# A change to a kernel

A Trainium2 kernel in raw Bass for eight cores. Each change is traced through the code before it is run; then its result is given, and at the end why.

## The inputs

From the reference program:

~~~python
kernel_name = 'mk_vit_tower_cls_d4_tok_img1024_r4_60f518'
~~~

The reference program's inputs, by name, type and shape, before any split over the cores:

~~~text
x: float32 [4, 5, 128, 128]
cls_tok: float32 [1, 1, 256]
L0_tok_W: float32 [320, 256]
L0_tok_gamma: float32 [256]
L0_attn_WQ: float32 [1024, 256]
L0_attn_bQ: float32 [1024]
L0_attn_WK: float32 [1024, 256]
L0_attn_bK: float32 [1024]
L0_attn_WV: float32 [1024, 256]
L0_attn_bV: float32 [1024]
L0_attn_WO: float32 [256, 1024]
L0_attn_bO: float32 [256]
L0_attn_Wg: float32 [1024, 256]
L0_attn_bg: float32 [1024]
L0_attn_alpha_logit: float32 [16, 64]
L0_attn_ln_gamma: float32 [256]
L0_attn_ln_beta: float32 [256]
L0_ffn_w1_shared: float32 [256, 1024]
L0_ffn_w2_shared: float32 [1024, 256]
L0_ffn_w1_routed: float32 [8, 256, 1024]
L0_ffn_w2_routed: float32 [8, 1024, 256]
L0_ffn_w_router: float32 [256, 8]
L1_attn_W_qkv: float32 [3072, 256]
L1_attn_b_qkv: float32 [3072]
L1_attn_W_o: float32 [256, 1024]
L1_attn_b_o: float32 [256]
L1_ffn_Wg: float32 [16, 256]
L1_ffn_W1: float32 [16, 256, 256]
L1_ffn_b1: float32 [16, 256]
L1_ffn_W2: float32 [16, 256, 256]
L1_ffn_b2: float32 [16, 256]
L1_ffn_W3: float32 [16, 256, 256]
L1_ffn_b3: float32 [16, 256]
L2_attn_Wq: float32 [256, 256]
L2_attn_Wk: float32 [256, 256]
L2_attn_Wv: float32 [256, 256]
L2_ffn_classifier_weight: float32 [40, 256]
L2_ffn_e_score_correction_bias: float32 [40]
L2_ffn_gate_up_proj: float32 [40, 256, 256]
L2_ffn_down_proj: float32 [32, 256, 128]
L3_attn_W_in: float32 [256, 1024]
L3_attn_W_delta: float32 [512, 512]
L3_attn_b_delta: float32 [512]
L3_attn_W_B: float32 [512, 16]
L3_attn_W_C: float32 [512, 16]
L3_attn_A_log: float32 [512, 16]
L3_attn_D_param: float32 [512]
L3_attn_W_out: float32 [512, 256]
L3_ffn_gate_w: float32 [8, 256]
L3_ffn_gate_b: float32 [8]
L3_ffn_w1: float32 [8, 1024, 256]
L3_ffn_b1: float32 [8, 1024]
L3_ffn_w2: float32 [8, 256, 1024]
L3_ffn_b2: float32 [8, 256]
~~~

## The kernel

This version passes the check below. Parts that the changes do not touch are left out, as marked.

~~~python
from contextlib import ExitStack
import numpy as np
import concourse.bass as bass
from concourse import mybir
P = 128
D = 256
C = D // P
CORES = 8
B = 4
N = 257
T = N + 1
OWN = 130
# ... lines 13 to 22 left out
H4 = 4
QUADS = 4
HP = 8
A0_W = 4 * C * P + D + 4 + P
A1_W = 3 * C * P + D + 3 + P
# ... lines 28 to 38 stand in the diff
        self.dn_parts = 1 if gated else self.groups
        self.bank_slots = 4 if width <= OWN else 2
        self.route_bank = 4 if gated else 6
# ... lines 42 to 51 stand in the diff
        table[n] = (at, at + w)
        at += w
    return table, at
CONSTS, CONST_W = columns(("ident", P), ("mean", P), ("headones", P), ("expo", NEXP), ("expo_r", NEXP), ("causal", SCW),
                          ("hide_key", 2 * P), ("hide_query", 2 * P), ("unpad", 2 * 64), ("block16", QUADS * 16), ("k_one", 1), ("first", C * OWN), ("carry", 1), ("late", 1))
# ... lines 57 to 59 left out
LOADS = [("a0", n, A0_W) for n in range(HP)] + FFNS[0].loads()
# ... lines 61 to 63 left out
PLACE = {(what, which): k for k, (what, which, _) in enumerate(LOADS)}
# ... lines 65 to 70 left out
def build(nc, dram, out):
    f32 = mybir.dt.float32
    fr = mybir.dt.float32r
# ... lines 74 to 76 left out
    AX = mybir.AxisListType
    ctx = ExitStack()
    with ctx:
        def sb(name, shape, dtype=f32):
            return ctx.enter_context(nc.sbuf_tensor(name, shape, dtype))
        sems = {}
        def sem(name):
            if name not in sems:
                assert len(sems) < 157, sorted(sems)
                sems[name] = ctx.enter_context(nc.semaphore(name))
            return sems[name]
        HT = sb("HT", [P, C, T])
        HO = sb("HO", [P, C, OWN])
        XN = sb("XN", [P, C, T])
        XN2 = sb("XN2", [P, C, T])
        XC = sb("XC", [P, C, T])
# ... lines 93 to 102 left out
        cwt = sb("cwt", [P, T])
        ring = sb("ring", [P, RING, RING_W])
        region = (nc.sbuf_base + 31) // 32 * 32
        class Arena:
            def __init__(self, at):
                self.at = at
            def take(self, name, *shape, dtype=f32, rows=P):
                t = nc.alloc_sbuf_tensor_at(name, [P] + list(shape), dtype, offset=region + 4 * self.at)
                self.at += (int(np.prod(shape)) + 7) // 8 * 8
                assert region + 4 * self.at <= nc.sbuf_usable_end, (name, self.at)
                return t[tuple([slice(0, rows)] + [slice(None)] * len(shape))]
        ps = ctx.enter_context(nc.psum_tensor("ps", [P, 8, BANK], f32))
        def const(name):
            a, b = CONSTS[name]
            return consts[:, a:b]
# ... lines 118 to 123 left out
        def over(row, n):
            return row.unsqueeze(1).broadcast_to([row.shape[0], n, row.shape[1]])
        def raw(what, which=0):
            k = PLACE[what, which]
            return ring[:, k % RING, 0:LOADS[k][2]]
        def loaded(eng, what, which=0):
# ... lines 130 to 133 left out
        def keep_clock(pe, n, x=ident, bank=7):
            for _ in range(n):
                pe.matmul(ps[:, bank, 0:P], x, x, start=True, stop=True)
        class Norm:
            count = high_count = 0
            def __init__(self, src, dst, ready, w=T, scale=1.0, eps=0, gamma=None, hi=None):
                self.src, self.dst, self.ready, self.parts = src, dst, ready, list(enumerate(parts(w)))
                self.scale, self.eps, self.gamma, self.hi = scale, eps, gamma, hi
                self.n, self.first_high = Norm.count + 1, Norm.high_count + 1
                Norm.count += len(self.parts)
                Norm.high_count += len(self.parts) * (hi is not None)
            def done(self, i=-1):
                return sem("ln_out"), self.n + i % len(self.parts)
# ... lines 147 to 196 left out
        def split3(pe, out, w, x, first, last):
            for n, (i, j) in enumerate(((0, 0), (0, 1), (1, 0))):
                mm = pe.matmul(out, w[i], x[j], start=(first and n == 0), stop=(last and n == 2))
            return mm
# ... lines 201 to 210 left out
        ar = Arena(floor)
# ... lines 212 to 247 left out
        ar = Arena(floor)
# ... lines 249 to 266 left out
        def a0_pe(pe):
# ... lines 268 to 270 left out
            def project(n):
# ... lines 272 to 300 left out
            def scores(n):
                pe.wait_ge(sem("a0_prep"), n + 1)
                pe.wait_ge(sem("a0_prepg"), n + 1)
                def block(r0, r1, c0, lhs, rhs):
                    for h in range(2):
                        rows = slice(64 * h, 64 * h + 64)
# ... lines 307 to 324 left out
            def mix(n):
                pe.wait_ge(sem("pair_vsb"), n + 1)
                if n == HP - 1:
                    keep_clock(pe, 10)
                pe.wait_ge(sem("pair_added"), n + 1)
                pe.matmul(ps[:, 3, 0:1], const("headones"), lastp[:, n % 2:n % 2 + 1], start=True, stop=True).then_inc(sem("a0_last"), 1)
                for h in range(2):
                    pe.wait_ge(sem("a0_at"), 2 * n + h + 1)
                    o, v = ps[64 * h:64 * h + 64, 6, :], vt0[n % 2][:, :, 64 * h:64 * h + 64]
                    pe.matmul(o[:, 0:N], v[:, 0, :], at0[h][:, 0:SC0], start=True, stop=False)
                    mm = pe.matmul(o[:, P:N], v[:, 1, :], at0[h][:, SC0:SCW], start=False, stop=True)
                mm.then_inc(sem("pair_o"), 1)
# ... lines 337 to 510 left out
        class Layer:
            steps = preset = 0
            all = []
            def __init__(self, f, src, ready):
# ... lines 515 to 526 left out
                self.cw_dram = nc.dram_tensor(f"{self.p}_rows", (f.rows, w), f32, kind="Internal").ap()
                self.slots = f.ahead + 1
                self.place(Arena(floor))
            def sem(self, n):
                return sem(f"ff_{n}")
# ... lines 532 to 542 left out
            def wait(self, eng, n, v):
                if v > 0:
                    eng.wait_ge(*self.at(n, v))
            def done(self):
                return self.at("added", self.total("added"))
# ... lines 548 to 552 left out
            def logits_pe(self, pe):
                f = self.f
                pe.wait_ge(sem("wr_in"), 16)
                pe.wait_ge(*self.norm.done())
                for j, t0 in enumerate(self.tiles):
                    for k in range(C):
                        mm = pe.matmul(ps[:, f.route_bank, j * 40:j * 40 + f.experts], XN[:, k, t0:t0 + P], self.wr[:, k, :], start=(k == 0), stop=(k == C - 1))
                mm.then_inc(self.sem("logits"), 1)
            def turn(self, pe):
                self.wait(pe, "cw", 1)
# ... lines 563 to 575 stand in the diff
                        self.wait(eng, f"rows{i}", 16)
                        return tile[:, u - a, :]
            def hidden(self, pe, u, g):
                f, w = self.f, self.f.width
                if f.split:
                    self.wait(pe, "wu", f.groups * u + g + 1)
# ... lines 582 to 613 left out
            def high_up(self, act, u, g):
                src, load = self.src("up", u)
                loaded(act, *load)
                if u >= self.slots:
                    self.wait(act, "hps", self.f.groups * (u - self.slots) + g + 1)
                act.copy(self.up_piece(self.wu[u % self.slots][0], g), self.up_piece(src, g)).then_inc(self.sem("wuhi"), 1)
            def low_up(self, dve, u, g):
                src, _ = self.src("up", u)
                hi, lo = (self.up_piece(x, g) for x in self.wu[u % self.slots])
                self.wait(dve, "wuhi", u * self.f.groups + g + 1)
                dve.tensor_tensor(lo, self.up_piece(src, g), hi.bitcast(f32), ALU.subtract).then_inc(self.sem("wu"), 1)
            def high_dn(self, act, u, g):
# ... lines 626 to 628 left out
                self.wait(act, "out", u + 1 - len(self.wd))
                act.copy(self.dn_piece(self.wd[s][0], g), self.dn_piece(src, g)).then_inc(self.sem("wdhi"), 1)
            def low_dn(self, dve, u, g):
                src, _ = self.src("dn", u)
                hi, lo = (self.dn_piece(x, g) for x in self.wd[u % len(self.wd)])
                self.wait(dve, "wdhi", u * self.f.dn_parts + g + 1)
                dve.tensor_tensor(lo, self.dn_piece(src, g), hi.bitcast(f32), ALU.subtract).then_inc(self.sem("wd"), 1)
# ... lines 636 to 663 left out
            def top(self, dve, k, e, v, r):
# ... lines 665 to 678 left out
            def route_act(self, act):
# ... lines 680 to 683 left out
                if self.p == "f1":
                    self.wait(act, "logits", 1)
                    act.activation(self.lg[:, :, 0:e], self.logits(), ACT.Exp, scale=-1.0).then_inc(self.sem("prob"), 1)
            def route_dve(self, dve):
# ... lines 688 to 690 left out
                scale = spread(red[:, 2, :], e)
                chosen, value = r[:, :, 0:e], v[:, :, 0:e]
                self.wait(dve, "logits", 1)
                if self.p in ("f0", "f2"):
                    yield from st(dve, dve.tensor_reduce(red[:, 0, :], logits, AX.X, ALU.max))
                    dve.tensor_tensor(self.lg[:, :, 0:e], logits, spread(red[:, 0, :], e), ALU.subtract).then_inc(self.sem("shifted"), 1)
# ... lines 697 to 699 left out
                if self.p == "f0":
# ... lines 701 to 705 left out
                    last = dve.tensor_tensor(x[:, :, 1:e + 1], x[:, :, 1:e + 1], scale, ALU.mult)
                if self.p == "f1":
# ... lines 708 to 718 left out
                    last = dve.scalar_tensor_tensor(x[:, :, 0:e], x[:, :, 0:e], 2.5, scale, ALU.mult, ALU.mult)
# ... lines 720 to 728 left out
                if self.p == "f3":
                    yield from st(dve, dve.tensor_tensor(value, logits, over(vec("gate_b"), nt), ALU.add))
                    yield from self.top(dve, 1, e, v, r)
                    last = dve.tensor_tensor(x[:, :, 0:e], chosen, value, ALU.not_equal)
                last.then_inc(self.sem("cw"), 1)
            def turned(self, dve):
                f = self.f
                self.wait(dve, "cwps", 1)
                dve.tensor_copy(self.cwt, ps[0:f.rows, f.route_bank + 1, 0:f.width]).then_inc(self.sem("cwt"), 1)
        class Gated(Layer):
            def place(self, ar):
# ... lines 740 to 774 stand in the diff
                            self.wait(pe, "sig", G - 2)
                            self.wait(pe, "raw", G - 2)
                            self.hidden(pe, s, g).then_inc(self.sem("hps"), 1)
                        if (s, g) == self.turn_at:
# ... lines 779 to 782 left out
            def output(self, pe, o):
                f, w = self.f, self.f.width
                self.wait(pe, "wd", o + 1)
                self.wait(pe, "hid", o + 1)
                if o == 0:
                    self.wait(pe, "cwt", 1)
                if self.p == "f1" and o == 0:
                    for d in range(C):
                        pe.matmul(ps[:, 4 + d, 0:w], vec("f1_b2")[0:16, d * P:(d + 1) * P], self.cwt, start=True, stop=False)
# ... lines 792 to 798 stand in the diff
                f, w = self.f, self.f.width
# ... lines 800 to 813 stand in the diff
                            self.wait(act, "raw", G - 1)
                            bias = vec("f1_b1")[:, s * f.mt + g:s * f.mt + g + 1] if self.p == "f1" else 0.0
# ... lines 816 to 846 stand in the diff
                            self.wait(dve, "hid", s - len(self.prod) + 1)
                            x, q = self.bank(G, 1), self.prod[s % len(self.prod)][:, g, :]
                            if self.p == "f1":
                                ins = dve.scalar_tensor_tensor(q, x, vec("f1_b3")[:, s * f.mt + g:s * f.mt + g + 1], self.sig[G % 2], ALU.add, ALU.mult)
# ... lines 851 to 883 stand in the diff
                al = Arena(weights_at)
                if f.split:
                    self.wu, self.wd = ([[al.take(f"{p}{n}{s}{x}", 2048, dtype=fr) for x in ("hi", "lo")] for s in range(2)] for n in ("wu", "wd"))
                    self.hid = [[ar.take(f"{p}hid{s}{x}", f.mt, w, dtype=fr) for x in ("hi", "lo")] for s in (1, 0)][::-1]
# ... lines 888 to 895 left out
            def bank(self, G, i):
# ... lines 897 to 907 left out
            def pe(self, pe):
                f, w = self.f, self.f.width
                self.norm.pe(pe)
                pe.wait_ge(*(self.norm.high() if f.split else self.norm.done()))
                def unit_hidden(u):
                    for g in range(f.groups):
                        G = u * f.groups + g
# ... lines 915 to 918 left out
                def outputs(u):
                    bank = self.out_bank(u)
                    if u == 1:
                        self.wait(pe, "cwt", 1)
                    self.wait(pe, "taken", u - 1)
                    if not f.split:
                        loaded(pe, "f3_dn", u)
                    for d in range(C):
                        if u == 0 and d == 1:
                            self.turn(pe)
                        for m in range(f.mt):
                            col, first, last = m * D + d * P, m == 0, m == f.mt - 1
                            out = ps[:, bank + d, 0:w]
                            if d == 0 and m % 2 == 0:
                                G = u * f.groups + m // 2 + 1
                                if f.split:
                                    self.wait(pe, "wd", G)
                                    self.wait(pe, "hid", G)
# ... lines 937 to 950 left out
            def act(self, act):
# ... lines 952 to 955 left out
                for u in range(f.units):
                    for g in range(f.groups):
                        G = u * f.groups + g
                        self.wait(act, "hps", G + 1)
                        if f.split:
                            self.wait(act, "hid", G - 2)
                            act.activation(self.raw[G % 3], self.bank_pair(G), ACT.Silu).then_inc(self.sem("sig"), 1)
                        else:
                            self.wait(act, "out", u - 1)
                            for i in range(2):
                                m = 2 * g + i
                                ins = act.activation(self.hid[u % 2][0][:, m, :], self.bank(G, i), ACT.Relu,
                                                     bias=vec("f3_b1")[:, u * f.mt + m:u * f.mt + m + 1])
                            ins.then_inc(self.sem("sig"), 1)
                        if f.split and u + 1 < f.units:
# ... lines 971 to 980 stand in the diff
            def dve(self, dve):
                f, w = self.f, self.f.width
                self.tokens_dve(dve)
                route = self.route_dve(dve)
# ... lines 985 to 987 left out
                def scale(u):
# ... lines 989 to 997 left out
                    ins.then_inc(self.sem("taken"), 1)
                    if u == f.units - 1:
                        self.wait(dve, "taken", u + 1)
                        self.wait(dve, "added", u)
                        dve.tensor_tensor(self.h[:, :, 0:w], self.h[:, :, 0:w], o, ALU.add).then_inc(self.sem("added"), 1)
                for u in range(f.units):
# ... lines 1004 to 1007 left out
                    for g in range(f.groups):
                        G = u * f.groups + g
                        hid = self.hid[u % 2]
                        if f.split:
# ... lines 1012 to 1014 left out
                            hi, lo = (x[:, 2 * g:2 * g + 2, :] for x in hid)
                            dve.tensor_copy(hi, r).then_inc(self.sem("hi"), 1)
# ... lines 1017 to 1023 left out
                        if f.split:
                            self.low_dn(dve, u, g)
                            self.wait(dve, "hi", G + 1)
                            dve.tensor_tensor(lo, r, hi.bitcast(f32), ALU.subtract).then_inc(self.sem("hid"), 1)
# ... lines 1028 to 1035 left out
            def pool(self, pool):
                w = self.f.width
                for u in range(self.f.units - 1):
                    self.wait(pool, "added", u)
                    self.wait(pool, "taken", u + 1)
                    pool.tensor_tensor(self.h[:, :, 0:w], self.h[:, :, 0:w], self.scaled[u % 2], ALU.add).then_inc(self.sem("added"), 1)
        f0 = Plain(FFNS[0], HT, h_a0)
        n1 = Norm(HT, XN2, f0.done(), scale=1.0 + RMS_EPS, eps=2, hi=xs[0])
        ar = Arena(attn)
# ... lines 1045 to 1054 left out
        def a1_pe(pe):
            n1.pe(pe)
            pe.wait_ge(*n1.high())
            def project(n):
# ... lines 1059 to 1085 left out
            def mix(n):
                pe.wait_ge(sem("pair_added"), HP + 1 + n + 1)
                if n == HP - 1:
                    keep_clock(pe, 7)
                pe.wait_ge(sem("a1_vs"), n + 1)
                for h in range(2):
                    o = ps[64 * h:64 * h + 64, 6, :]
                    pe.matmul(o[:, 0:N], vs1[:, 0, 64 * h:64 * h + 64], at1[h][:, 0:SC0], start=True, stop=False)
                    mm = pe.matmul(o[:, P:N], vs1[:, 1, 64 * h:64 * h + 64], at1[h][:, SC0:SCW], start=False, stop=True)
                mm.then_inc(sem("pair_o"), 1)
# ... lines 1096 to 1113 left out
        def a1_act(act):
# ... lines 1115 to 1119 left out
            def take(n):
                w = raw("a1", n)
                act.wait_ge(sem("a1_proj"), n + 1)
                act.activation(q1[n % 2], ps[:, 0, 0:N], ACT.Identity, bias=w[:, 1024:1025])
                act.activation(k1[n % 2], ps[:, 1, 0:N], ACT.Identity, bias=w[:, 1025:1026]).then_inc(sem("pair_qk"), 1)
            def exps(n):
                for h in range(2):
                    act.wait_ge(sem("a1_max"), 2 * n + h + 1)
                    for i, (a, b, c) in enumerate(((0, SC0, 0), (SC0, SCW, T))):
                        e = act.activation(at1[h][:, a:b], ps[:, 4 + h, c:c + b - a], ACT.Exp, bias=nmax1[:, h, i:i + 1], accum_out=sum1[:, h, i:i + 1])
                    e.then_inc(sem("a1_exp"), 1)
# ... lines 1131 to 1145 left out
        def a1_dve(dve):
# ... lines 1147 to 1169 left out
            def hide(n):
                dve.wait_ge(sem("pair_s"), 2 * HP + 2 * n + 2)
                for h in range(2):
                    dve.tensor_reduce(nmax1[:, h, 0:1], ps[:, 4 + h, 0:SC0], AX.X, ALU.max, negate=True)
                    dve.tensor_reduce(nmax1[:, h, 1:2], ps[:, 4 + h, T:T + SC1], AX.X, ALU.max, negate=True).then_inc(sem("a1_max"), 1)
            def values(n):
                dve.wait_ge(sem("pair_vsb"), HP + n + 1)
                dve.wait_ge(sem("a1_exp"), 2 * n + 2)
                dve.reciprocal(rs1, sum1).then_inc(sem("a1_rs"), 1)
# ... lines 1179 to 1183 left out
            def take(n):
                dve.wait_ge(sem("pair_o"), HP + n + 1)
                dve.tensor_copy(og1[:, 0:N - 1], ps[:, 6, 0:N - 1])
                dve.tensor_tensor(og1[:, N - 1:N], ps[:, 6, N - 1:N], vl1[:, n % 2:n % 2 + 1], ALU.add).then_inc(sem("pair_og"), 1)
# ... lines 1188 to 1210 left out
        f1 = Gated(FFNS[1], HT, h_a1)
        n2 = Norm(HT, XN, f1.done())
        ar = Arena(floor)
        HEADS = H4 * QUADS
        HALVES, UNITS2 = 2 * QUADS, 4 * QUADS
        q2, k2 = ([ar.take(f"{x}{j}", N) for j in range(QUADS)] for x in ("q2", "k2"))
        vt2, vr2 = ar.take("vt2", 2, HEADS, 32), ar.take("vr2", HEADS, 32, rows=HEADS)
        qlx2, kl2 = ar.take("qlx2", QUADS, H4, 32), ar.take("kl2", QUADS, HEADS)
        nmx2, ml2 = ar.take("nmx2", QUADS, 2, H4, 32), ar.take("ml2", QUADS)
# ... lines 1220 to 1232 stand in the diff
            wv = lambda k: raw("a2v")[:, k * D:(k + 1) * D]
            def values():
                loaded(pe, "a2v")
                for t in range(2):
                    for k in range(C):
# ... lines 1238 to 1241 left out
            def project(j):
                b = 4 + 2 * (j % 2)
                loaded(pe, "a2")
                if j >= 2:
                    pe.wait_ge(sem("a2_qk"), j - 1)
                for i in range(2):
                    for k in range(C):
# ... lines 1249 to 1274 stand in the diff
            def last_keys():
                pe.wait_ge(sem("a2_qm"), QUADS)
                for j in range(QUADS):
                    mm = pe.matmul(ps[0:HEADS, 7, 0:N], kl2[:, j], q2[j], start=(j == 0), stop=(j == QUADS - 1))
                mm.then_inc(sem("a2_lps"), 1)
            def unit(u):
# ... lines 1281 to 1342 stand in the diff
                b = 4 + 2 * (j % 2)
                act.wait_ge(sem("a2_proj"), 2 * j + 1)
                act.activation(q2[j], ps[:, b, 0:N], ACT.Copy, scale=QS)
                act.wait_ge(sem("a2_proj"), 2 * j + 2)
                act.activation(k2[j], ps[:, b + 1, 0:N], ACT.Identity, bias=const("k_one")).then_inc(sem("a2_qk"), 1)
            def exps(u):
# ... lines 1349 to 1359 stand in the diff
            for j in range(QUADS):
# ... lines 1361 to 1376 stand in the diff
                dve.wait_ge(sem("a2_vps"), 1)
                dve.wait_ge(sem("a2_zero"), 4)
                for t in range(2):
                    dve.tensor_copy(vt2[:, t, :, 0:ONE], ps[:, 0, t * D:(t + 1) * D].rearrange("p (h x) -> p h x", x=16))
                own_head = ident[0:HEADS, 0:HEADS]
                dve.tensor_copy(vr2[:, :, ONE], own_head)
                dve.tensor_tensor(vr2[:, :, 0:ONE], ps[0:HEADS, 1, 0:D].rearrange("p (h x) -> p h x", x=16), spread(own_head, 16), ALU.mult).then_inc(sem("a2_vsb"), 1)
            def last_token(j):
                dve.wait_ge(sem("a2_qk"), j + 1)
# ... lines 1386 to 1394 stand in the diff
                dve.scalar_tensor_tensor(q2[j][:, N - 1:N], const("k_one"), ml2[:, j:j + 1], q2[j][:, N - 1:N], ALU.mult, ALU.add)
# ... lines 1396 to 1427 stand in the diff
            pool.memset(vt2[:, :, :, ONE:32], 0.0).then_inc(sem("a2_zero"), 1)
            pool.wait_ge(sem("a2_zero"), 1)
            pool.memset(vt2[:, :, :, ONE], 1.0).then_inc(sem("a2_zero"), 1)
            pool.memset(vr2, 0.0).then_inc(sem("a2_zero"), 1)
            pool.memset(nmx2, 0.0).then_inc(sem("a2_zero"), 1)
        h_a2 = (sem("a2_taken"), 2)
        f2 = Gated(FFNS[2], HT, h_a2)
        XP = XN2
        n3 = Norm(HT, XP, f2.done())
        ar = Arena(a3_floor)
# ... lines 1438 to 1473 left out
        def a3_pe(pe):
# ... lines 1475 to 1533 left out
            def total(q):
# ... lines 1535 to 1538 left out
                rows = 1 if j % 2 else 2
# ... lines 1540 to 1628 left out
        def a3_dve(dve):
# ... lines 1630 to 1632 left out
            first = const("first").bitcast(u32).rearrange("p (c t) -> p c t", t=OWN)
# ... lines 1634 to 1651 left out
                dve.scalar_tensor_tensor(dg3[:, 0, n, :], over(ident, 2), const("late"), spread(bt_out[0][:, n], P), ALU.mult, ALU.mult).then_inc(sem("a3_dg_low"), 1)
# ... lines 1653 to 1678 left out
            dve.tensor_scalar(bt3[:, 0, :], bt_out[0], const("late"), None, ALU.mult).then_inc(sem("a3_bt"), 1)
# ... lines 1680 to 1703 left out
        def a3_pool(pool):
            def diagonals(j):
                n = slice(2 * j, 2 * j + 2)
                for t in range(2):
                    pool.tensor_tensor(dg3[:, t, n, :], over(ident, 2), spread(bt3[:, t, n], P), ALU.mult).then_inc(sem("a3_dg_high"), 1)
# ... lines 1709 to 1729 left out
        f3 = Plain(FFNS[3], HO, h_a3)
        def freed(k):
            what, u, _ = LOADS[k]
            return {"a0": (sem("pair_y"), u + 1), "a1": (sem("pair_y"), HP + u + 1), "a2": (sem("a2_proj"), 2 * QUADS), "a2v": (sem("a2_vps"), 1),
# ... lines 1734 to 1738 left out
        def source(k):
            what, u, _ = LOADS[k]
            return dram["w_" + what][u]
        block = ctx.enter_context(nc.Block())
# ... lines 1743 to 1749 stand in the diff
            sp.wait_ge(*f3.done())
            sp.dma_start(out.rearrange("(c p) t -> p c t", p=P), HO[:, :, :]).then_inc(sem("stored"), 16)
            sp.wait_ge(sem("stored"), 16)
        @block.tensor
        def _(pe):
# ... lines 1755 to 1765 left out
        def _(act):
# ... lines 1767 to 1777 left out
        def _(dve):
# ... lines 1779 to 1786 left out
            f2.dve(dve)
            a3_dve(dve)
            f3.dve(dve)
        @block.gpsimd
# ... lines 1791 to 1797 stand in the diff
            f3.pool(pool)
def constants(core):
    out = np.zeros((P, CONST_W), np.float32)
    r = np.arange(P)
# ... lines 1802 to 1834 left out
def layouts(i):
# ... lines 1836 to 1850 left out
    for m in range(HP):
        rows = slice(m * P, (m + 1) * P)
# ... lines 1853 to 1858 left out
    for m in range(HP):
        rows = slice(m * P, (m + 1) * P)
# ... lines 1861 to 1875 left out
    gu, dn = i["L2_ffn_gate_up_proj"], i["L2_ffn_down_proj"]
# ... lines 1877 to 1899 left out
~~~

## The check

Each version is built for the chip and then run in the instruction-level simulator with its race detector on. The run must end, and the outputs must be finite and agree with the reference within bounds. A version can fail by a data race, a semaphore race, a deadlock, NaN or inf, wrong values, a read of memory that it has not written, or a refusal by the build. The simulator fills memory that was never written with NaN and refuses most reads of bytes that still belong to an earlier tile.

## Change 1, to the kernel above

~~~diff
--- before.py
+++ after.py
@@ -28,11 +28,11 @@
 A2_W = QUADS * 2 * C * P
 DI, NS, KT = 512, 16, 4
 class Ffn:
-    def __init__(self, name, units, mt, gated, experts, rows, top, width, ahead, lag, up_load, dn_load):
+    def __init__(self, name, units, mt, gated, experts, rows, top, width, ahead, lag, lead, up_load, dn_load, loads_first):
         self.name, self.units, self.mt, self.gated = name, units, mt, gated
         self.experts, self.rows, self.top, self.width = experts, rows, top, width
-        self.ahead, self.lag = ahead, lag
-        self.up_load, self.dn_load = up_load, dn_load
+        self.ahead, self.lag, self.lead = ahead, lag, lead
+        self.up_load, self.dn_load, self.loads_first = up_load, dn_load, loads_first
         mats = 2 if gated else 1
         self.groups = mt * mats // 2
         self.up_w, self.dn_w = mats * C * mt * P, mt * D
@@ -42,10 +42,10 @@
         self.split = name != "f3"
     def loads(self):
         up = [(u - self.ahead, f"{self.name}_up", u // self.up_load, self.up_load * self.up_w) for u in range(0, self.units, self.up_load)]
-        dn = [(u + self.lag, f"{self.name}_dn", u // self.dn_load, self.dn_load * self.dn_w) for u in range(0, self.units, self.dn_load)]
+        dn = [(u + self.lag - self.lead, f"{self.name}_dn", u // self.dn_load, self.dn_load * self.dn_w) for u in range(0, self.units, self.dn_load)]
         return [x[1:] for x in sorted(up + dn, key=lambda x: x[0])]
-FFNS = [Ffn("f0", 9, 8, False, 8, 9, 2, T, 1, 0, 1, 1), Ffn("f1", 16, 2, True, 16, 16, 4, T, 3, 6, 2, 4),
-        Ffn("f2", 32, 1, True, 40, 33, 6, T, 5, 11, 4, 8), Ffn("f3", 8, 8, False, 8, 8, 1, OWN, 1, 0, 1, 1)]
+FFNS = [Ffn("f0", 9, 8, False, 8, 9, 2, T, 1, 0, 0, 1, 1, 9), Ffn("f1", 16, 2, True, 16, 16, 4, T, 3, 7, 2, 2, 4, 10),
+        Ffn("f2", 32, 1, True, 40, 33, 6, T, 5, 13, 7, 4, 8, 10), Ffn("f3", 8, 8, False, 8, 8, 1, OWN, 1, 0, 0, 1, 1, 8)]
 def columns(*parts):
     at, table = 0, {}
     for n, w in parts:
@@ -563,13 +563,12 @@
                 for j, t0 in enumerate(self.tiles):
                     mm = pe.transpose(ps[0:self.f.rows, self.f.route_bank + 1, t0:t0 + P], self.cw[:, j, 0:self.f.rows], ident)
                 mm.then_inc(self.sem("cwps"), 1)
-            def rows_out(self, act):
-                self.wait(act, "cwt", 1)
-                act.dma_start(self.cw_dram, self.cwt).then_inc(self.sem("rows_out"), 16)
-            def rows_in(self, act):
-                self.wait(act, "rows_out", 16)
+            def rows(self, sp):
+                self.wait(sp, "cwt", 1)
+                sp.dma_start(self.cw_dram, self.cwt).then_inc(self.sem("rows_out"), 16)
+                self.wait(sp, "rows_out", 16)
                 for i, (a, b, tile) in enumerate(self.chunks):
-                    act.dma_start(tile, self.cw_dram[a:b, :].unsqueeze(0).broadcast_to([P, b - a, self.f.width])).then_inc(self.sem(f"rows{i}"), 16)
+                    sp.dma_start(tile, self.cw_dram[a:b, :].unsqueeze(0).broadcast_to([P, b - a, self.f.width])).then_inc(self.sem(f"rows{i}"), 16)
             def weight_row(self, eng, u):
                 for i, (a, b, tile) in enumerate(self.chunks):
                     if a <= u < b:
@@ -740,35 +739,29 @@
                 f, p, w = self.f, self.p, self.f.width
                 al = Arena(weights_at)
                 self.wu = [[al.take(f"{p}wu{s}{x}", f.up_w, dtype=fr) for x in ("hi", "lo")] for s in range(self.slots)]
-                self.wd = [[al.take(f"{p}wd{s}{x}", f.dn_w, dtype=fr) for x in ("hi", "lo")] for s in range(4)]
+                self.wd = [[al.take(f"{p}wd{s}{x}", f.dn_w, dtype=fr) for x in ("hi", "lo")] for s in range({"f1": 5, "f2": 11}[p])]
                 cut = f.rows // 2
                 early = al.take(f"{p}rowsa", cut, w)
                 assert al.at <= floor
                 self.hid = [[ar.take(f"{p}hid{s}{x}", f.groups, w, dtype=fr) for x in ("hi", "lo")] for s in range(3)]
-                self.prod = [ar.take(f"{p}prod{s}", f.groups, w) for s in range(f.lag + 4)]
+                self.prod = [ar.take(f"{p}prod{s}", f.groups, w) for s in range(f.lag + 2)]
                 self.sig = [ar.take(f"{p}sig{s}", w) for s in range(2)]
                 late = ar.take(f"{p}rowsb", f.rows - cut, w)
-                first = 2
-                self.chunks = [(0, first, early[:, 0:first, :]), (first, cut, early[:, first:cut, :]), (cut, f.rows, late)]
+                first, second = 1, 4
+                self.chunks = [(0, first, early[:, 0:first, :]), (first, second, early[:, first:second, :]), (second, cut, early[:, second:cut, :]), (cut, f.rows, late)]
             def bank(self, G, i):
                 return ps[:, (0, 2, 6)[G % 3] + i, 0:self.f.width]
             def steps_range(self):
-                return range(self.f.units + self.f.lag + 3)
+                return range(self.f.units + self.f.lag + 2)
             @property
             def turn_at(self):
-                return {"f1": (4, 0), "f2": (6, 0)}[self.p]
-            @property
-            def out_at(self):
-                return {"f1": (4, 1), "f2": (6, 0)}[self.p]
-            @property
-            def in_at(self):
-                return {"f1": (6, 1), "f2": (9, 0)}[self.p]
+                return {"f1": (3, 0), "f2": (4, 0)}[self.p]
             def pe(self, pe):
                 f, w = self.f, self.f.width
                 self.norm.pe(pe)
                 pe.wait_ge(*self.norm.high())
                 for s in self.steps_range():
-                    o = s - f.lag - 3
+                    o = s - f.lag - 2
                     for g in range(f.groups):
                         G = s * f.groups + g
                         if s < f.units:
@@ -792,7 +785,7 @@
                 fresh, final = o == 0 and self.p != "f1", o == f.units - 1
                 for d in range(C):
                     for m in range(f.mt):
-                        mm = split3(pe, ps[:, 4 + d, 0:w], [x[:, m * D + d * P:m * D + (d + 1) * P] for x in self.wd[o % 4]],
+                        mm = split3(pe, ps[:, 4 + d, 0:w], [x[:, m * D + d * P:m * D + (d + 1) * P] for x in self.wd[o % len(self.wd)]],
                                     [x[:, m, :] for x in self.hid[o % 3]], fresh and m == 0, final and m == f.mt - 1)
                 mm.then_inc(self.sem("out"), 1)
             def act(self, act):
@@ -800,14 +793,10 @@
                 self.norm.act(act)
                 self.route_act(act)
                 for s in self.steps_range():
-                    v, l = s - f.lag, s - f.lag - 1
+                    v, r = s - f.lag + f.lead, s - f.lag
                     if s == f.units:
                         ready_table(act, ACT.Ln)
                     for g in range(f.groups):
-                        if g == 0 and 0 <= l < f.units:
-                            self.wait(act, "raws", l + 1)
-                            self.wait(act, "out", l - 2)
-                            act.copy(self.hid[l % 3][0], self.prod[l % len(self.prod)]).then_inc(self.sem("hi"), 1)
                         if s < f.units:
                             G = s * f.groups + g
                             self.wait(act, "hps", G + 1)
@@ -816,31 +805,36 @@
                             act.activation(self.sig[G % 2], self.bank(G, 0), ACT.Silu, bias=bias).then_inc(self.sem("sig"), 1)
                         if s + f.ahead < f.units:
                             self.high_up(act, s + f.ahead, g)
-                        if (s, g) == self.out_at:
-                            self.rows_out(act)
-                        if (s, g) == self.in_at:
-                            self.rows_in(act)
                         if g:
                             continue
+                        if 0 <= r < f.units:
+                            self.wait(act, "raws", r + 1)
+                            self.wait(act, "out", r - 2)
+                            act.copy(self.hid[r % 3][0], self.prod[r % len(self.prod)]).then_inc(self.sem("hi"), 1)
                         if 0 <= v < f.units:
                             self.high_dn(act, v, 0)
             def dve(self, dve):
                 f, w = self.f, self.f.width
                 self.tokens_dve(dve)
                 route = self.route_dve(dve)
-                if self.p == "f2":
-                    next(route)
+                for _ in range({"f1": 7, "f2": 9}[self.p]):
                     next(route)
                 for s in self.steps_range():
-                    v, l = s - f.lag, s - f.lag - 2
+                    v, r, l = s - f.lag + f.lead, s - f.lag, s - f.lag - 1
+                    if 0 <= r < f.units:
+                        row = self.weight_row(dve, r)
+                        self.wait(dve, "raw", f.groups * (r + 1))
+                        q = self.prod[r % len(self.prod)]
+                        dve.tensor_tensor(q, q, over(row, f.groups), ALU.mult).then_inc(self.sem("raws"), 1)
+                    if 0 <= l < f.units:
+                        self.wait(dve, "hi", l + 1)
+                        hi, lo = self.hid[l % 3]
+                        dve.tensor_tensor(lo, self.prod[l % len(self.prod)], hi.bitcast(f32), ALU.subtract).then_inc(self.sem("hid"), 1)
                     for g in range(f.groups):
                         if (s, g) == self.turn_at:
                             for _ in route:
                                 pass
-                        if g == 0 and 0 <= l < f.units:
-                            self.wait(dve, "hi", l + 1)
-                            hi, lo = self.hid[l % 3]
-                            dve.tensor_tensor(lo, self.prod[l % len(self.prod)], hi.bitcast(f32), ALU.subtract).then_inc(self.sem("hid"), 1)
+                            self.turned(dve)
                         if s < f.units:
                             G = s * f.groups + g
                             self.wait(dve, "sig", G + 1)
@@ -851,33 +845,22 @@
                             else:
                                 ins = dve.tensor_tensor(q, x, self.sig[G % 2], ALU.mult)
                             ins.then_inc(self.sem("raw"), 1)
-                        if s == 0 and g == 0 and self.p == "f1":
-                            next(route)
-                        if v < 0:
-                            next(route, None)
+                        next(route, None)
                         if s + f.ahead < f.units:
                             self.low_up(dve, s + f.ahead, g)
-                        if (s, g) == self.turn_at:
-                            self.turned(dve)
-                        if v < 0:
-                            next(route, None)
-                        if g == 0 and 0 <= v < f.units:
-                            self.low_dn(dve, v, 0)
+                        next(route, None)
+                    if 0 <= v < f.units:
+                        self.low_dn(dve, v, 0)
                 if self.p == "f2":
                     self.wait(dve, "zero", 2)
                 self.wait(dve, "out", f.units)
                 dve.tensor_tensor(HT[:, :, :], HT[:, :, :], ps[:, 4:6, 0:w], ALU.add).then_inc(self.sem("added"), 1)
             def pool(self, pool):
-                f = self.f
-                for v in range(f.units):
-                    cwb = self.weight_row(pool, v)
-                    self.wait(pool, "raw", f.groups * (v + 1))
-                    q = self.prod[v % len(self.prod)]
-                    pool.tensor_tensor(q, q, over(cwb, f.groups), ALU.mult).then_inc(self.sem("raws"), 1)
-                    if self.p == "f2" and v == 24:
-                        pool.tensor_tensor(XC[:, :, :], XN[:, :, :], over(self.weight_row(pool, f.units), C), ALU.mult).then_inc(self.sem("zero"), 1)
-                        self.wait(pool, "zero", 1)
-                        pool.tensor_tensor(HT[:, :, :], HT[:, :, :], XC[:, :, :], ALU.add).then_inc(self.sem("zero"), 1)
+                if self.p == "f2":
+                    pool.wait_ge(*self.norm.done())
+                    pool.tensor_tensor(XC[:, :, :], XN[:, :, :], over(self.weight_row(pool, self.f.units), C), ALU.mult).then_inc(self.sem("zero"), 1)
+                    self.wait(pool, "zero", 1)
+                    pool.tensor_tensor(HT[:, :, :], HT[:, :, :], XC[:, :, :], ALU.add).then_inc(self.sem("zero"), 1)
         class Plain(Layer):
             def place(self, ar):
                 f, p, w = self.f, self.p, self.f.width
@@ -971,10 +954,6 @@
                             self.high_up(act, u + 1, g)
                         if f.split:
                             self.high_dn(act, u, g)
-                        if (u, g) == (1, f.groups - 1):
-                            self.rows_out(act)
-                        if (u, g) == (2, 0):
-                            self.rows_in(act)
                 if f.split:
                     ready_table(act, ACT.Ln)
                     self.wait(act, "out", f.units - 1)
@@ -1220,13 +1199,15 @@
         pt2 = [ar.take(f"pt2{i}", 2, H4, N) for i in range(2)]
         pl2 = ar.take("pl2", N, rows=HEADS)
         os2 = [ar.take(f"os2{i}", N) for i in range(2)]
-        rc2, zo2 = ar.take("rc2", N), ar.take("zo2", N)
+        rc2, zo2 = [ar.take(f"rc2{c}", N) for c in range(C)], ar.take("zo2", N)
         QS = 1.0 / 16
         ONE = 16
+        LAST = HALVES
+        PHASE1 = [(0, 0), (1, 0), (2, 0), (3, 4), (4, 0), (LAST, 4), (5, 0), (6, 4), (7, 0)]
+        SLOT2 = [2 * (u % 3) for u in range(UNITS2 - 2)] + [0, 2]
+        FINAL2 = [4, 0]
         def unit2(u):
             return u // 4, u // 2 % 2, u % 2
-        def unit_bank(u):
-            return 2 * (u % 3)
         def a2_pe(pe):
             n2.pe(pe)
             pe.wait_ge(*n2.done())
@@ -1249,26 +1230,35 @@
                         col = ((2 * j + i) * C + k) * P
                         mm = pe.matmul(ps[:, b + i, 0:N], raw("a2")[:, col:col + P], XN[:, k, 0:N], start=(k == 0), stop=(k == C - 1))
                     mm.then_inc(sem("a2_proj"), 1)
-            def score(n):
+            def free(bank):
+                if bank:
+                    pe.wait_ge(sem("a2_qk"), QUADS)
+                    for n in taken[bank][-1:]:
+                        pe.wait_ge(*((sem("a2_ml"), 1) if n == LAST else (sem("a2_m"), n + 1)))
+                else:
+                    pe.wait_ge(sem("a2_vsb"), 1)
+                    for n in taken[bank][-1:]:
+                        pe.wait_ge(sem("a2_m"), n + 1)
+            taken = {0: [], 4: []}
+            def score(n, bank):
+                free(bank)
+                taken[bank].append(n)
+                if n == LAST:
+                    pe.wait_ge(sem("a2_ql"), QUADS)
+                    for j in range(QUADS):
+                        mm = pe.matmul(ps[:, bank + j, 0:N], qlx2[:, j].rearrange("p h x -> p (h x)"), k2[j], start=True, stop=True)
+                    mm.then_inc(sem("a2_sl"), 1)
+                    return
                 j, i = n // 2, n % 2
                 pe.wait_ge(sem("a2_qk"), j + 1)
-                if n:
-                    pe.wait_ge(sem("a2_m"), n)
-                else:
-                    pe.wait_ge(sem("a2_vsb"), 1)
+                if n >= 2:
+                    keep_clock(pe, 2, bank=bank)
                 for h in range(H4):
                     r = slice(32 * h, 32 * h + 32)
-                    mm = pe.matmul(ps[:, h, 0:N], q2[j][r, i * P:(i + 1) * P], k2[j][r, :], start=True, stop=True)
+                    mm = pe.matmul(ps[:, bank + h, 0:N], q2[j][r, i * P:(i + 1) * P], k2[j][r, :], start=True, stop=True)
                 mm.then_inc(sem("a2_s"), 1)
-            def last_queries():
-                pe.wait_ge(sem("a2_qk"), QUADS)
-                pe.wait_ge(sem("a2_ql"), QUADS)
-                for j in range(QUADS):
-                    mm = pe.matmul(ps[:, 4 + j, 0:N], qlx2[:, j].rearrange("p h x -> p (h x)"), k2[j], start=True, stop=True)
-                mm.then_inc(sem("a2_sl"), 1)
             def place(j):
-                pe.wait_ge(sem("a2_ml"), 1)
-                pe.wait_ge(sem("a2_m"), 2 * j + 2)
+                pe.wait_ge(sem("a2_m"), max(7, 2 * j + 2))
                 for i in range(2):
                     mm = pe.transpose(ps[:, 4 + j, i * P:(i + 1) * P], nmx2[:, j, i].rearrange("p h x -> p (h x)"), ident)
                 mm.then_inc(sem("a2_t"), 1)
@@ -1281,62 +1271,58 @@
                 j, t, p = unit2(u)
                 if u < 2:
                     pe.wait_ge(sem("a2_m"), HALVES)
-                if u == 2:
-                    pe.wait_ge(sem("a2_qm"), 2)
-                pe.wait_ge(sem("a2_qm"), j + 1)
-                if u >= 3:
-                    pe.wait_ge(sem("a2_e"), u - 2)
+                pe.wait_ge(sem("a2_qm"), max(j + 1, 2 if u >= 2 else 1))
+                if u in SAME_SLOT:
+                    pe.wait_ge(sem("a2_e"), SAME_SLOT[u] + 1)
                 for i in range(2):
                     h = 2 * p + i
                     r = slice(32 * h, 32 * h + 32)
-                    mm = pe.matmul(ps[:, unit_bank(u) + i, 0:N], k2[j][r, t * P:(t + 1) * P], q2[j][r, :], start=True, stop=True)
+                    mm = pe.matmul(ps[:, SLOT2[u] + i, 0:N], k2[j][r, t * P:(t + 1) * P], q2[j][r, :], start=True, stop=True)
                 mm.then_inc(sem("a2_u"), 1)
-            def mix(j):
+            SAME_SLOT = {u: max(x for x in range(u) if SLOT2[x] == SLOT2[u]) for u in range(3, UNITS2)}
+            def mix(m):
+                j, t = m // 2, m % 2
                 b = 6 + j % 2
-                pe.wait_ge(sem("a2_e"), 4 * j + 4)
-                if j == 0:
-                    pe.wait_ge(sem("a2_qm"), QUADS)
-                    pe.wait_ge(sem("a2_el"), 1)
-                if j >= 2:
-                    pe.wait_ge(sem("a2_taken"), 1)
-                for t in range(2):
-                    for h in range(H4):
-                        pe.matmul(ps[32 * h:32 * h + 32, b, 0:N], vt2[:, t, H4 * j + h, :], pt2[j % 2][:, t, h, :],
-                                  start=(t == 0), stop=(t == 1), skip_group_check=True)
-                pe.matmul(ps[:, b, 0:N], vr2[:, H4 * j:H4 * (j + 1), :].rearrange("p h x -> p (h x)"), pl2, start=False, stop=True, skip_group_check=True).then_inc(sem("a2_o"), 1)
+                if t == 0:
+                    if j == 0:
+                        pe.wait_ge(sem("a2_el"), 1)
+                    if j >= 2:
+                        pe.wait_ge(sem("a2_os"), j - 1)
+                    pe.matmul(ps[:, b, 0:N], vr2[:, H4 * j:H4 * (j + 1), :].rearrange("p h x -> p (h x)"), pl2, start=True, stop=False, skip_group_check=True)
+                pe.wait_ge(sem("a2_e"), 2 * m + 2)
+                for h in range(H4):
+                    mm = pe.matmul(ps[32 * h:32 * h + 32, b, 0:N], vt2[:, t, H4 * j + h, :], pt2[j % 2][:, t, h, :],
+                                   start=False, stop=(t == 1), skip_group_check=True)
+                mm.then_inc(sem("a2_o"), 1)
             def final(c):
                 pe.wait_ge(sem("a2_os"), 2 * c + 2)
+                pe.wait_ge(sem("a2_e"), (12, UNITS2)[c])
                 for b in range(2):
                     for i in range(2):
-                        mm = pe.matmul(ps[64 * i:64 * i + 64, 6 + b, 0:N], const("unpad")[:, 64 * b:64 * b + 64], os2[i], start=True, stop=True)
+                        mm = pe.matmul(ps[64 * i:64 * i + 64, FINAL2[c] + b, 0:N], const("unpad")[:, 64 * b:64 * b + 64], os2[i], start=True, stop=True)
                 mm.then_inc(sem("a2_f"), 1)
             values()
             project(0)
             project(1)
-            score(0)
-            project(2)
-            score(1)
-            project(3)
-            score(2)
-            last_queries()
-            for n in range(3, HALVES):
-                score(n)
-                if n >= 4:
-                    place(n - 4)
-            for u in range(4):
+            for n, (which, bank) in enumerate(PHASE1):
+                score(which, bank)
+                if n < 2:
+                    project(n + 2)
+            for j in range(QUADS):
+                place(j)
+            for u in range(3):
                 unit(u)
             last_keys()
-            for j in range(QUADS):
-                for x in range(4):
-                    if j + 1 < QUADS:
-                        unit(4 * (j + 1) + x)
-                    if x == 1:
-                        mix(j)
-                    if x == 3 and j % 2:
-                        if j == QUADS - 1:
-                            keep_clock(pe, 4, bank=0)
-                        final(j // 2)
-            keep_clock(pe, 6, bank=0)
+            for m in range(2 * QUADS):
+                for u in (2 * m + 3, 2 * m + 4):
+                    if u == UNITS2 - 2:
+                        final(0)
+                    if u < UNITS2:
+                        unit(u)
+                mix(m)
+            keep_clock(pe, 4, bank=2)
+            final(1)
+            keep_clock(pe, 10, bank=2)
         def a2_act(act):
             n2.act(act)
             def projected(j):
@@ -1349,11 +1335,11 @@
                 j, t, p = unit2(u)
                 act.wait_ge(sem("a2_u"), u + 1)
                 if j >= 2:
-                    act.wait_ge(sem("a2_o"), j - 1)
-                b = unit_bank(u)
+                    act.wait_ge(sem("a2_o"), 2 * (j - 1))
+                b = SLOT2[u]
                 act.activation(pt2[j % 2][:, t, 2 * p:2 * p + 2, :], ps[:, b:b + 2, 0:N], ACT.Exp).then_inc(sem("a2_e"), 1)
             def take(j):
-                act.wait_ge(sem("a2_o"), j + 1)
+                act.wait_ge(sem("a2_o"), 2 * (j + 1))
                 if j >= 2:
                     act.wait_ge(sem("a2_f"), 1)
                 act.copy(os2[j % 2], ps[:, 6 + j % 2, 0:N]).then_inc(sem("a2_os"), 1)
@@ -1361,16 +1347,22 @@
                 projected(j)
             for k in range(f2.f.ahead):
                 f2.high_up(act, k, 0)
-            for u in range(4):
+            for u in range(3):
                 exps(u)
             act.wait_ge(sem("a2_lps"), 1)
             act.activation(pl2, ps[0:HEADS, 7, 0:N], ACT.Exp).then_inc(sem("a2_el"), 1)
-            for j in range(QUADS):
-                for x in range(4):
-                    if j + 1 < QUADS:
-                        exps(4 * (j + 1) + x)
-                    if x == 2:
-                        take(j)
+            for m in range(2 * QUADS):
+                for u in (2 * m + 3, 2 * m + 4):
+                    if u < UNITS2:
+                        exps(u)
+                if m >= 2 and m % 2 == 0:
+                    take(m // 2 - 1)
+            take(QUADS - 1)
+            b = FINAL2[1]
+            act.wait_ge(sem("a2_f"), 2)
+            act.activation(rc2[1], ps[:, b + 1, 0:N], ACT.Ln).then_inc(sem("a2_ln"), 1)
+            act.wait_ge(sem("a2_ln"), 1)
+            act.activation(rc2[1], rc2[1], ACT.Exp, scale=-1.0).then_inc(sem("a2_rc"), 1)
         def a2_dve(dve):
             n2.dve(dve)
             def taken_values():
@@ -1386,9 +1378,13 @@
                 heads = const("block16")[:, j * HEADS:(j + 1) * HEADS]
                 dve.tensor_scalar(qlx2[:, j], spread(heads[:, H4 * j:H4 * (j + 1)], 32), q2[j][:, N - 1:N], None, ALU.mult)
                 dve.tensor_scalar(kl2[:, j], heads, k2[j][:, N - 1:N], None, ALU.mult).then_inc(sem("a2_ql"), 1)
-            def maxima(n):
+            def maxima(n, bank):
+                if n == LAST:
+                    dve.wait_ge(sem("a2_sl"), 1)
+                    dve.tensor_reduce(ml2, ps[:, bank:bank + QUADS, 0:N], AX.X, ALU.max, negate=True).then_inc(sem("a2_ml"), 1)
+                    return
                 dve.wait_ge(sem("a2_s"), n + 1)
-                dve.tensor_reduce(nmx2[:, n // 2, n % 2, :, ONE], ps[:, 0:H4, 0:N], AX.X, ALU.max, negate=True).then_inc(sem("a2_m"), 1)
+                dve.tensor_reduce(nmx2[:, n // 2, n % 2, :, ONE], ps[:, bank:bank + H4, 0:N], AX.X, ALU.max, negate=True).then_inc(sem("a2_m"), 1)
             def lowered(j):
                 dve.wait_ge(sem("a2_ql"), j + 1)
                 dve.wait_ge(sem("a2_ml"), 1)
@@ -1396,32 +1392,25 @@
                 dve.wait_ge(sem("a2_t"), j + 1)
                 dve.tensor_tensor(q2[j][:, 0:N - 1], q2[j][:, 0:N - 1], ps[:, 4 + j, 0:N - 1], ALU.add).then_inc(sem("a2_qm"), 1)
             def add(c):
+                b = FINAL2[c]
                 dve.wait_ge(sem("a2_f"), c + 1)
-                dve.reciprocal(rc2, ps[:, 7, 0:N]).then_inc(sem("a2_rc"), 1)
+                if c == 0:
+                    dve.reciprocal(rc2[0], ps[:, b + 1, 0:N]).then_inc(sem("a2_rc"), 1)
                 dve.wait_ge(sem("a2_rc"), c + 1)
-                dve.tensor_tensor(zo2, ps[:, 6, 0:N], rc2, ALU.mult).then_inc(sem("a2_zo"), 1)
+                dve.tensor_tensor(zo2, ps[:, b, 0:N], rc2[c], ALU.mult).then_inc(sem("a2_zo"), 1)
                 dve.wait_ge(sem("a2_zo"), c + 1)
                 dve.tensor_tensor(HT[:, c, 0:N], HT[:, c, 0:N], zo2, ALU.add).then_inc(sem("a2_taken"), 1)
             taken_values()
             last_token(0)
-            maxima(0)
-            last_token(1)
-            maxima(1)
-            last_token(2)
-            last_token(3)
-            maxima(2)
-            dve.wait_ge(sem("a2_sl"), 1)
-            dve.tensor_reduce(ml2, ps[:, 4:4 + QUADS, 0:N], AX.X, ALU.max, negate=True).then_inc(sem("a2_ml"), 1)
-            for n in range(3, HALVES):
-                maxima(n)
-                if n >= 5:
-                    lowered(n - 5)
-            lowered(QUADS - 1)
-            for k in range(f2.f.ahead - 2):
+            for n, (which, bank) in enumerate(PHASE1):
+                maxima(which, bank)
+                if n < 3:
+                    last_token(n + 1)
+            for j in range(QUADS):
+                lowered(j)
+            for k in range(f2.f.ahead):
                 f2.low_up(dve, k, 0)
             add(0)
-            for k in range(f2.f.ahead - 2, f2.f.ahead):
-                f2.low_up(dve, k, 0)
             add(1)
         def a2_pool(pool):
             pool.wait_ge(*f1.done())
@@ -1743,7 +1732,10 @@
         @block.sync
         def _(sp):
             tok_load(sp)
+            rows_at = {PLACE[f"{x.p}_up", 0] + x.f.loads_first: x for x in (f0, f1, f2, f3)}
             for k, (_, _, words) in enumerate(LOADS):
+                if k in rows_at:
+                    rows_at[k].rows(sp)
                 if k >= RING:
                     sp.wait_ge(*freed(k - RING))
                 sp.dma_start(ring[:, k % RING, 0:words], source(k)).then_inc(sem(f"ring{k % RING}"), 16)
@@ -1791,7 +1783,6 @@
         def _(pool):
             a0_pool(pool)
             f0.pool(pool)
-            f1.pool(pool)
             a2_pool(pool)
             f2.pool(pool)
             a3_pool(pool)
~~~

### Trace

1. Diff in order.
 - `Ffn`: gains `lead` and `loads_first`; f1 lag 7, f2 lag 13; `dn` loads sort earlier.
 - `rows`: the row DMAs move from ACT to SP.
 - `Gated`: `wd` 5/11 slots, `prod` lag+2, four row chunks, `turn_at` (3,0)/(4,0), output at `s - lag - 2`.
 - `Gated` act/dve/pool: the `raws` multiply moves from Pool to DVE; the Pool zero-expert work comes earlier.
 - `Plain`: row calls removed.
 - a2: `rc2` becomes two buffers; new `PHASE1`, `SLOT2`, `FINAL2`; banks 0-7 reassigned; `mix` by halves; ACT computes `rc2[1]` with new `a2_ln`.
 - SP: `rows_at`. Pool: `f1.pool` removed.

2. Space. Weights side in words: f1 is 8·1024 + 10·512 + 8·258 = 15376; f2 is 12·512 + 22·256 + 16·258 = 15904. The split `Plain` takes 8·2048 = 16384 from the same base. The value of `floor` is left out. Growth above it is small: `prod` for f1 goes from 10 to 9 slots and for f2 stays at 15.

3. Gated slots, f1 (lag 7). At s=9, `prod[0]` is rewritten; the wait is `hid` ≥ 9-9+1 = 1, and DVE made `hid` 1 at s=8 (l=0). ACT's copy of unit 0 was waited for through `hi`. `wd` has 5 slots: at s=10, v=5 waits `out` ≥ 1, and PE gives output 0 at its step 9. The last step s=24 gives o=15. For f2, v=11 at s=17 waits `out` 1, produced at PE step 15. These close.

4. Can the earlier route calls block? `route_act` waits on `logits` before any `sig`, so in f1 PE must issue logits before G=3, where `sig` ≥ 1 would bind; at that point `raw` G-2 is also at most 0. Seven `next` calls before s=0 therefore make no cycle. `turned` at (3,0) needs PE past hidden G=6, which waits `raw` 4, and DVE has finished G=5. The number of yields is in left-out lines.

5. Can SP block the loads? In f1 the order is up0..up4, dn0, up5, up6, dn1, up7, dn2, dn3, with rows before dn2. In f2 it is up0, up1, up2, dn0, up3, up4, dn1, up5, up6, dn2, up7, dn3, with rows before up7. DVE needs row 0 of f2 at s=13, before `low_dn(7)` at that step's end. If load 8 or 9 had to wait for dn0 (RING 5 or 6), a cycle would be possible; with RING 8 load 9 reuses up1, freed at about s=2. RING is left out, so no fault is shown.

6. Pool's zero expert. Does the HT add overtake readers of HT? `weight_row(pool, 32)` waits for the last row chunk, hence `rows_out`, `cwt`, `cwps`, and PE's earlier wait on `norm.high()`. DVE waits `zero` 2 before adding. XC was already overwritten in the old code while hidden units remained, so `hidden` does not read it. This is ordered.

7. a2 phase 1. score(0..2) use bank 0 with `a2_vsb` 1, then `a2_m` 1, 2. score(3) on banks 4-7 waits `a2_qk` 4. score(4) waits `a2_m` 3; LAST waits `a2_m` 4 and `a2_ql` 4; score(5) `a2_m` 5; score(6) `a2_ml` 1; score(7) `a2_m` 6. DVE follows the same order and supplies `last_token(1..3)` before LAST. `place` waits for 7, 7, 7, 8, which frees banks 4-7. No bank is shared by two engines here.

8. a2 units. SLOT2 is 0,2,4 repeating through u=13, then 0,2. Unit 2 waits `a2_qm` 2, freeing banks 4 and 5. Unit 12 waits `a2_e` 10; unit 14 waits 13; unit 15 waits 14. mix(0) waits `a2_el` 1, and PE has already waited on `a2_qm` 4 in `last_keys`. The vr2 matmul with start covers 128 output partitions, so it clears and sets all four quadrants' bits; the four head matmuls accumulate, as the Trainium skill's PSUM page states for has_written. mix(4) waits `a2_os` 1 from take(0) at ACT m=2, which waits `a2_o` 2. No cycle.

9. Finals. final(0) precedes unit 14 at m=5, waits `a2_os` 2 and `a2_e` 12, and writes banks 4 and 5. final(1) waits `a2_os` 4 and `a2_e` 16 and writes banks 0 and 1. `keep_clock` uses bank 2, free after unit 15's exp. Bank use is clean.

10. Who increments `a2_rc`? On DVE: `dve.reciprocal(rc2[0], ps[:, b + 1, 0:N]).then_inc(sem("a2_rc"), 1)`, followed by `dve.wait_ge(sem("a2_rc"), c + 1)`, which is ≥ 1. On ACT: `act.activation(rc2[1], rc2[1], ACT.Exp, scale=-1.0).then_inc(sem("a2_rc"), 1)`. The latter is meant as the second count. Is it ordered after DVE's? ACT's waits are `a2_f` 2 and `a2_ln` 1. `a2_ln` is its own. `a2_f` 2 comes from final(1), which needs `a2_os` 4 and `a2_e` 16.

11. Follow those back for any dependence on add(0). `a2_os` comes from take(3): `a2_o` 8 and `a2_f` 1. `a2_f` 1 is PE's final(0), not DVE's use of it. `a2_o` needs `a2_e`, `a2_os`, `a2_el`. `a2_e` needs `a2_u`, whose last DVE input is `a2_qm` 4 from lowered(3). After lowered(3) DVE performs five `low_up` calls and then add(0), and nothing on PE or ACT waits for these. The old `pe.wait_ge(sem("a2_taken"), 1)` is gone and the old reciprocals were all DVE's. So with DVE delayed, ACT may raise `a2_rc` to 1 first; DVE's ≥ 1 wait then passes on ACT's increment while the reciprocal into `rc2[0]` is in flight. The Trainium skill's VectorE page says the drain does not make a same-engine read after write safe, so the wait carries real weight.

12. Weighing. The slots, banks and the SP order close or rest on unprinted constants. The `a2_rc` fault rests only on printed lines: one wait, two increments from different engines with no order between them, even if usual timing puts DVE first. A detector that reasons about order should report this. The forecast is a semaphore race on `a2_rc`, before any wrong value.

Verdict before the run: it fails with a semaphore race (chance of passing: 13 in 100).

### Result

The version failed with a semaphore race.

~~~text
SemaphoreRace: Activation (I-6124) increments semaphore 226:a2_rc from 1 to 2 and is not ordered after DVE (I-8117)'s wait for it >= 1, which can be met by DVE (I-8116) (incremented it to 1) and also by this update: on hardware the wait may pass after either.
~~~

## Trying a fix

Steps 10 and 11 found this fault: ACT's `rc2[1]` Exp (I-6124) and DVE's `rc2[0]` reciprocal (I-8116) both feed `a2_rc`, read by the wait I-8117. Each engine's result needs its own count; `a2_ln`, raised only by ACT, can carry ACT's without a new semaphore.

~~~diff
--- before.py
+++ after.py
@@ -1363,5 +1363,5 @@
             act.activation(rc2[1], ps[:, b + 1, 0:N], ACT.Ln).then_inc(sem("a2_ln"), 1)
             act.wait_ge(sem("a2_ln"), 1)
-            act.activation(rc2[1], rc2[1], ACT.Exp, scale=-1.0).then_inc(sem("a2_rc"), 1)
+            act.activation(rc2[1], rc2[1], ACT.Exp, scale=-1.0).then_inc(sem("a2_ln"), 1)
         def a2_dve(dve):
             n2.dve(dve)
@@ -1397,5 +1397,5 @@
                 if c == 0:
                     dve.reciprocal(rc2[0], ps[:, b + 1, 0:N]).then_inc(sem("a2_rc"), 1)
-                dve.wait_ge(sem("a2_rc"), c + 1)
+                dve.wait_ge(*((sem("a2_rc"), 1) if c == 0 else (sem("a2_ln"), 2)))
                 dve.tensor_tensor(zo2, ps[:, b, 0:N], rc2[c], ALU.mult).then_inc(sem("a2_zo"), 1)
                 dve.wait_ge(sem("a2_zo"), c + 1)
~~~

`a2_rc` now has one increment, from DVE, and its wait for 1 counts it. `a2_ln` reaches 1 after Ln and 2 after Exp; ACT waits for 1 before Exp, and DVE waits for 2, so both counts are ordered. No semaphore is added and no cycle arises, since ACT never waits for `add`. The remaining risk is a second fault that the race hid, in f2 or the SP order, which rest partly on lines left out. Chance of passing: 85 in 100.

The patched version failed with a data race.

~~~text
RaceCondition: Single-core race (core 0)
WRITE(zo2_170) without proper synchronization with prior op READ(zo2_170) which is DVE instruction #671, but this WRITE is only synchronized with DVE instructions through #670.
Prior Instruction I-8120 : DVE TensorTensor out=[dt.float32@HT_set:[[516, 128], [1, 257]]] in=[dt.float32@HT_set:[[516, 128], [1, 257]], dt.float32@zo2_170_set:[[257, 128], [1, 257]]] op=AluOpType.add  update:S[a2_taken]++1
Current Instruction I-8123 : DVE TensorTensor out=[dt.float32@zo2_170_set:[[257, 128], [1, 257]]] in=[dt.float32@ps_set:[[4096, 128], [1, 257]], dt.float32@rc21_169_set:[[257, 128], [1, 257]]] op=AluOpType.mult  update:S[a2_zo]++1
~~~

### A second try, on top of the first

The `a2_rc` race is gone, and a second fault that it hid now shows. I-8120 is the HT add of `add(0)`, which reads `zo2` and raises `a2_taken`; I-8123 is the multiply of `add(1)`, which writes `zo2` again. Both run on DVE, but the writer is synchronized only through instruction 670, and the reader is 671. Before change 1, `mix(2)` on PE waited for `a2_taken` 1, and DVE's wait for `a2_f` 2 carried that order back. Change 1 replaced that wait by `a2_os`, so the waits for `a2_f` 2 and `a2_ln` 2 say nothing of `add(0)`'s last read. The write needs a wait for `a2_taken` 1. DVE itself is the right place: a wait put back on PE would tie `mix` to `add(0)` again, and a second `zo2` would need space.

~~~diff
--- before.py
+++ after.py
@@ -1398,4 +1398,6 @@
                     dve.reciprocal(rc2[0], ps[:, b + 1, 0:N]).then_inc(sem("a2_rc"), 1)
                 dve.wait_ge(*((sem("a2_rc"), 1) if c == 0 else (sem("a2_ln"), 2)))
+                if c:
+                    dve.wait_ge(sem("a2_taken"), c)
                 dve.tensor_tensor(zo2, ps[:, b, 0:N], rc2[c], ALU.mult).then_inc(sem("a2_zo"), 1)
                 dve.wait_ge(sem("a2_zo"), c + 1)
~~~

For `c` equal to 1, DVE waits for the count that I-8120 raises before it writes `zo2`. The second increment of `a2_taken` comes after that wait on DVE, so it cannot race. `add(0)` stands earlier in the same queue, so no deadlock can arise. The patch takes no space and no semaphore. The remaining risk is a further hidden fault in f2, a3 or the row loads on SP, some of whose lines are left out. Chance of passing: 84 in 100.

The patched version passed the check.

The run confirms both waits in the simulator; the patched version was not run on a chip. The patch cures both faults: ACT's result has its own count on `a2_ln`, and the second write of `zo2` waits for its last reader. It keeps the change whole, but that multiply now waits until the HT add of `add(0)` has completed. A second `zo2` buffer would also mend the second fault, without that wait, for at least 257 more words in each partition; whether they fit rests on lines left out. The first try's sentence "Each engine's result needs its own count" is too strict: a shared count would also do if ACT's increment were ordered after DVE's.

## Why change 1 failed

The deciding rule, shown by the messages and the code, is that, where every increment adds 1 as here, a counted wait identifies its producer only if other increments are ordered after that wait or after the increments it counted. Before the change every increment of this counter came from DVE, in program order.

The second rule, as the race message applies it, is that a buffer used again needs its last reader's completion ordered before the next write, on one engine too. PE's old `pe.wait_ge(sem("a2_taken"), 1)` gave that order indirectly, and the change took it away.

A chip could be harmed by the first fault. If ACT came first, DVE's multiply could start with its reciprocal still in flight, and the Trainium skill's VectorE page says the drain does not make a same-engine read after write safe. That needs a much delayed DVE; not run. For the second fault the evidence is the simulator's message alone: it was not shown that a chip would overwrite `zo2` before the earlier instruction on the same engine had read it.

The trace in hindsight. The forecast was right, and by the true cause; steps 10 and 11 decided it. Step 11 also noted that PE's wait for `a2_taken` 1 was gone, but it did not ask what else that wait ordered. The reuse of the single `zo2` was therefore missed, and it showed only once the first race was mended.

Step 4 is false in one place: "at that point `raw` G-2 is also at most 0". At G=3, `self.wait(pe, "raw", G - 2)` asks for 1. Its conclusion holds only if PE issues the logits before that group. The line that issues them is not printed; the patched version's pass, with that part unchanged, shows that no deadlock arises there.

Steps 2, 4 and 5 rested partly on left-out lines: `floor`, the route's yields and `RING`. The patched version's pass, with those parts unchanged, shows that in the simulator they neither stop the build nor deadlock.

To carry over. When part of a computation moves to another engine but keeps incrementing the old semaphore, follow the new increment's waits back. Order it after every lower-count wait, or after the increments that such a wait counts, or give it its own count. Where a cross-engine wait was removed, list every buffer reuse that it ordered, on the same engine too.
